# Loading, splitting and multiplying the final adjacency piece of each chunk in four parts, with new landing semaphores and per-part counts

A Trainium2 kernel in raw Bass, reviewed for correctness before it was run.

## The reference

~~~python
import numpy as np
import jax
import jax.numpy as jnp
def _softmax(x, axis=-1):
    return jax.nn.softmax(x, axis=axis)
def _gelu(x):
    return jax.nn.gelu(x, approximate=True)
def _silu(x):
    return jax.nn.silu(x)
def _sigmoid(x):
    return jax.nn.sigmoid(x)
def _layernorm(x, axis=-1, eps=1e-05):
    m = jnp.mean(x, axis=axis, keepdims=True)
    v = jnp.var(x, axis=axis, keepdims=True)
    return (x - m) / jnp.sqrt(v + eps)
def _scatter_add(tgt, idx, src, axis=0):
    return tgt.at[idx].add(src)
def _segment_sum(src, seg, n):
    return jax.ops.segment_sum(src, seg, n)
kernel_name = 'mk_adj_preln_d1_adj_r2_30725a'
def setup_inputs(seed: int=0):
    np.random.seed(seed)
    _w = jnp.asarray
    def _rec_inputs():
        import jax
        import jax.numpy as jnp
        _gk = jax.random.key(seed)
        x = -0.0005207 + 1.001 * jax.random.normal(jax.random.fold_in(_gk, 1), (8192, 128), jnp.float32)
        _a = jax.random.bernoulli(jax.random.fold_in(_gk, 2), 0.00195312, (8192, 8192))
        _a = jnp.logical_or(_a, jnp.swapaxes(_a, -1, -2))
        _a = jnp.logical_or(_a, jnp.eye(8192, dtype=bool))
        _af = _a.astype(jnp.float32)
        _af = _af * jax.random.uniform(jax.random.fold_in(_gk, 3), (8192, 8192), jnp.float32, 0.05, 1)
        adj = _af
        return (x, adj)
    x, adj = _rec_inputs()
    def _L0_gnn_setup():
        import jax, jax.numpy as jnp
        import numpy as np
        ALPHA = 0.1
        N, F = (8192, 128)
        key = jax.random.key(seed)
        k1, k2, k3 = jax.random.split(key, 3)
        x = jax.random.normal(k1, (N, F), dtype=jnp.float32)
        adj = jax.random.uniform(k2, (N, N), dtype=jnp.float32)
        h = jax.random.normal(k3, (N, F), dtype=jnp.float32)
        return {'x': x, 'adj': adj, 'h': h}
    _L0_gnn_all = _L0_gnn_setup()
    _L0_gnn_in = {k: v for k, v in _L0_gnn_all.items() if k in ('h',)}
    del _L0_gnn_all
    return {'x': x, 'adj': adj, 'L0_gnn_h': _L0_gnn_in['h']}
def reference(x, adj, L0_gnn_h):
    import jax
    import jax.numpy as jnp
    def _L0_gnn_ref(x, adj, h):
        import jax, jax.numpy as jnp
        import numpy as np
        ALPHA = 0.1
        N, F = (8192, 128)
        return (1.0 - ALPHA) * (adj @ x) + ALPHA * h
    h = jnp.maximum(_layernorm(x, axis=-1), 0.0)
    x = x + _L0_gnn_ref(h, adj, L0_gnn_h)
    return x
_drawn_inputs = setup_inputs
def setup_inputs(seed=0):
    import zlib
    import numpy as np
    out = dict(_drawn_inputs(seed))
    spreads = {}
    factors = {'L0_gnn_h': 3.787}
    for name, (base, spread) in spreads.items():
        noise = np.random.default_rng([zlib.crc32(name.encode()), seed]).standard_normal(out[name].shape)
        drawn = base * np.exp(spread * noise) if base else spread * noise
        out[name] = jnp.asarray(drawn.astype(out[name].dtype))
    for name, factor in factors.items():
        out[name] = (out[name] * factor).astype(out[name].dtype)
    return out
~~~

## The kernel before

This version passed the check below.

~~~python
from contextlib import ExitStack
import concourse.bass as bass
from concourse import mybir
N, F = 8192, 128
P = 128
BLOCKS = N // P
CHUNK_BLOCKS = 4
COLS = CHUNK_BLOCKS * P
CHUNKS = BLOCKS // CHUNK_BLOCKS
PIECE_BLOCKS = 4
PIECES = BLOCKS // PIECE_BLOCKS
PIECE = PIECE_BLOCKS * COLS
ALPHA = 0.1
EPS = 1e-5
LOOP_CHUNKS = 3
LOOPS = (CHUNKS - 1) // LOOP_CHUNKS
LOOP_PIECES = LOOP_CHUNKS * PIECES
BANKS = 3
RAW_SLOTS, SPLIT_SLOTS = 6, 3
assert 1 + LOOPS * LOOP_CHUNKS == CHUNKS and LOOP_CHUNKS % BANKS == 0
assert LOOP_PIECES % RAW_SLOTS == 0 and LOOP_PIECES % SPLIT_SLOTS == 0
GROUP_SIZES = [4, 4, 8, 8, 16, 16, 8]
GROUPS = [(sum(GROUP_SIZES[:g]), sum(GROUP_SIZES[:g + 1])) for g in range(len(GROUP_SIZES))]
X_BEFORE_PIECE = {0: [0], 1: [1, 2], 2: [3], 3: [4], 4: [5], 5: [6]}
LOAD_H0_AT = 6
STORE_AT = 9
COPY_X_AT = 6
TRANSPOSE_AT = 8
RESIDUAL_AT = 12
FINISH_AT = 1
def build(nc, x, adj, h0, out):
    fp32, fp32r = mybir.dt.float32, mybir.dt.float32r
    ALU = mybir.AluOpType
    ACT = mybir.ActivationFunctionType
    ctx = ExitStack()
    with ctx:
        def sb(name, shape, dt=fp32):
            return ctx.enter_context(nc.sbuf_tensor(name, shape, dt))
        def ps(name, shape):
            return ctx.enter_context(nc.psum_tensor(name, shape, fp32))
        def sem(name):
            return ctx.enter_context(nc.semaphore(name))
        x_sb = sb("x_sb", [P, BLOCKS, F])
        h_hi = sb("h_hi", [P, BLOCKS, F], fp32r)
        h_lo = sb("h_lo", [P, BLOCKS, F], fp32r)
        raw = sb("raw", [P, RAW_SLOTS, PIECE])
        h0_sb = sb("h0_sb", [P, COLS])
        x_chunk = sb("x_chunk", [P, CHUNK_BLOCKS, F])
        residual = sb("residual", [P, COLS])
        finished = sb("finished", [P, COLS])
        ident = sb("ident", [P, P])
        stats = sb("stats", [P, BLOCKS, 6])
        mean_var = sb("mean_var", [P, BLOCKS, 2])
        var_eps = sb("var_eps", [P, BLOCKS])
        std = sb("std", [P, BLOCKS])
        rstd = sb("rstd", [P, BLOCKS])
        newton = sb("newton", [P, BLOCKS])
        shift = sb("shift", [P, BLOCKS])
        with nc.sbuf_tensor("h_full", [P, BLOCKS, F], fp32) as h_full:
            pass
        a_hi = sb("a_hi", [P, SPLIT_SLOTS, PIECE], fp32r)
        a_lo = sb("a_lo", [P, SPLIT_SLOTS, PIECE], fp32r)
        acc = ps("acc", [P, BANKS, COLS])
        x_t = ps("x_t", [P, COLS])
        x_landed = [sem(f"x_landed{g}") for g in range(len(GROUPS))]
        raw_landed = [sem(f"raw_landed{s}") for s in range(RAW_SLOTS)]
        h0_landed = sem("h0_landed")
        stored = sem("stored")
        ident_zero = sem("ident_zero")
        ident_ready = sem("ident_ready")
        var_ready = sem("var_ready")
        std_ready = sem("std_ready")
        scale_ready = sem("scale_ready")
        h_full_ready = sem("h_full_ready")
        h_hi_ready = sem("h_hi_ready")
        h_lo_ready = sem("h_lo_ready")
        hi_ready = sem("hi_ready")
        lo_ready = sem("lo_ready")
        piece_used = sem("piece_used")
        x_chunk_ready = sem("x_chunk_ready")
        x_t_ready = sem("x_t_ready")
        residual_ready = sem("residual_ready")
        finished_ready = sem("finished_ready")
        dve_step = sem("dve_step")
        def raw_slot(local):
            return local % RAW_SLOTS
        def raw_turn(i, local):
            return i * (LOOP_PIECES // RAW_SLOTS) + local // RAW_SLOTS
        def pieces_through(i, local):
            return i * LOOP_PIECES + (local + 1)
        def split_through(i, local):
            return i * LOOP_PIECES + (local + 1 - PIECES)
        def chunk_pieces(j):
            return [(p, j * PIECES + p) for p in range(PIECES)]
        x_v = x.rearrange("(p b) f -> p b f", b=BLOCKS)
        block = ctx.enter_context(nc.Block())
        @block.sync
        def _(sp):
            def load_piece(i, c, p, local):
                before = local - RAW_SLOTS
                if before >= PIECES:
                    sp.wait_ge(lo_ready, split_through(i, before))
                elif before >= 0:
                    sp.wait_ge(piece_used, pieces_through(i, before))
                sp.dma_start(raw[:, raw_slot(local), :],
                             adj[c, p, :, :]).then_inc(raw_landed[raw_slot(local)], 16)
            for p, local in chunk_pieces(0):
                for g in X_BEFORE_PIECE.get(p, []):
                    a, b = GROUPS[g]
                    sp.dma_start(x_sb[:, a:b, :], x_v[:, a:b, :]).then_inc(x_landed[g], 16)
                load_piece(0, 0, p, local)
                if p == LOAD_H0_AT:
                    sp.dma_start(h0_sb[:, :], h0[0, :, :]).then_inc(h0_landed, 16)
            with sp.Fori(0, LOOPS) as i:
                for j in range(1, LOOP_CHUNKS + 1):
                    c = i * LOOP_CHUNKS + j
                    for p, local in chunk_pieces(j):
                        load_piece(i, c, p, local)
                        if p == LOAD_H0_AT:
                            sp.wait_ge(residual_ready, c)
                            sp.dma_start(h0_sb[:, :], h0[c, :, :]).then_inc(h0_landed, 16)
                        if p == STORE_AT:
                            sp.wait_ge(finished_ready, c)
                            sp.dma_start(out[c - 1, :, :], finished[:, :]).then_inc(stored, 16)
            sp.wait_ge(finished_ready, CHUNKS)
            sp.dma_start(out[CHUNKS - 1, :, :], finished[:, :]).then_inc(stored, 16)
            sp.wait_ge(stored, 16 * CHUNKS)
        @block.gpsimd
        def _(pool):
            nc.gpsimd.memset(ident[:, :], 0.0).then_inc(ident_zero, 1)
            pool.wait_ge(ident_zero, 1)
            nc.gpsimd.affine_select(out=ident[:, :], in_=ident[:, :], compare_op=ALU.not_equal, fill=1.0,
                                    base=0, pattern=[[-1, P]], channel_multiplier=1).then_inc(ident_ready, 1)
        @block.scalar
        def _(act):
            def normalise(g):
                a, b = GROUPS[g]
                act.wait_ge(var_ready, g + 1)
                nc.scalar.activation(std[:, a:b], var_eps[:, a:b], ACT.Sqrt).then_inc(std_ready, 1)
                act.wait_ge(scale_ready, g + 1)
                for k in range(a, b):
                    last = nc.scalar.activation(h_full[:, k, :], x_sb[:, k, :], ACT.Relu,
                                                bias=shift[:, k:k + 1], scale=rstd[:, k:k + 1])
                last.then_inc(h_full_ready, 1)
            def high_h(g):
                a, b = GROUPS[g]
                act.wait_ge(h_full_ready, g + 1)
                nc.scalar.activation(h_hi[:, a:b, :], h_full[:, a:b, :], ACT.Copy).then_inc(h_hi_ready, 1)
            for g in range(len(GROUPS)):
                normalise(g)
                if g:
                    high_h(g - 1)
            high_h(len(GROUPS) - 1)
            nc.scalar.activation(x_chunk[:, :, :], x_sb[:, 0:CHUNK_BLOCKS, :], ACT.Copy).then_inc(x_chunk_ready, 1)
            act.wait_ge(h_lo_ready, len(GROUPS))
            with act.Fori(0, LOOPS) as i:
                for j in range(1, LOOP_CHUNKS + 1):
                    c = i * LOOP_CHUNKS + j
                    for p, local in chunk_pieces(j):
                        act.wait_ge(raw_landed[raw_slot(local)], raw_turn(i, local) * 16 + 16)
                        act.wait_ge(piece_used, pieces_through(i, local - SPLIT_SLOTS))
                        nc.scalar.activation(a_hi[:, local % SPLIT_SLOTS, :], raw[:, raw_slot(local), :],
                                             ACT.Copy).then_inc(hi_ready, 1)
                        if p == COPY_X_AT:
                            act.wait_ge(x_t_ready, c)
                            act.wait_ge(residual_ready, c)
                            nc.scalar.activation(x_chunk[:, :, :],
                                                 x_sb[:, bass.ds(c * CHUNK_BLOCKS, CHUNK_BLOCKS), :],
                                                 ACT.Copy).then_inc(x_chunk_ready, 1)
        @block.vector
        def _(dve):
            steps = [0]
            def link(instruction):
                steps[0] += 1
                instruction.then_inc(dve_step, 1)
                dve.wait_ge(dve_step, steps[0])
            def statistics(g):
                a, b = GROUPS[g]
                dve.wait_ge(x_landed[g], 16)
                for k in range(a, b):
                    last = nc.vector.bn_stats(stats[:, k, :], x_sb[:, k, :])
                link(last)
                for k in range(a, b):
                    last = nc.vector.bn_aggr(mean_var[:, k, :], stats[:, k, :])
                link(last)
                v, r, n = var_eps[:, a:b], rstd[:, a:b], newton[:, a:b]
                nc.vector.tensor_scalar(v, mean_var[:, a:b, 1], EPS, None, ALU.add).then_inc(var_ready, 1)
                dve.wait_ge(std_ready, g + 1)
                link(nc.vector.reciprocal(r, std[:, a:b]))
                link(nc.vector.tensor_tensor(n, r, r, ALU.mult))
                link(nc.vector.tensor_tensor(n, n, v, ALU.mult))
                link(nc.vector.tensor_scalar(n, n, -0.5, 1.5, ALU.mult, ALU.add))
                link(nc.vector.tensor_tensor(r, r, n, ALU.mult))
                nc.vector.scalar_tensor_tensor(out=shift[:, a:b], in0=mean_var[:, a:b, 0], scalar=-1.0,
                                               in1=r, op0=ALU.mult, op1=ALU.mult).then_inc(scale_ready, 1)
            def low_h(g):
                a, b = GROUPS[g]
                dve.wait_ge(h_hi_ready, g + 1)
                nc.vector.tensor_tensor(h_lo[:, a:b, :], h_full[:, a:b, :],
                                        h_hi[:, a:b, :].bitcast(fp32), ALU.subtract).then_inc(h_lo_ready, 1)
            def add_residual(c):
                dve.wait_ge(h0_landed, c * 16 + 16)
                dve.wait_ge(x_t_ready, c + 1)
                nc.vector.scalar_tensor_tensor(out=residual[:, :], in0=h0_sb[:, :], scalar=ALPHA, in1=x_t[:, :],
                                               op0=ALU.mult, op1=ALU.add).then_inc(residual_ready, 1)
            def finish(c, bank):
                dve.wait_ge(piece_used, c * PIECES)
                dve.wait_ge(residual_ready, c)
                nc.vector.scalar_tensor_tensor(out=finished[:, :], in0=acc[:, bank, :], scalar=1.0 - ALPHA,
                                               in1=residual[:, :], op0=ALU.mult,
                                               op1=ALU.add).then_inc(finished_ready, 1)
            for g in range(len(GROUPS)):
                statistics(g)
                if g >= 2:
                    low_h(g - 2)
            low_h(len(GROUPS) - 2)
            low_h(len(GROUPS) - 1)
            add_residual(0)
            with dve.Fori(0, LOOPS) as i:
                for j in range(1, LOOP_CHUNKS + 1):
                    c = i * LOOP_CHUNKS + j
                    for p, local in chunk_pieces(j):
                        dve.wait_ge(hi_ready, split_through(i, local))
                        dve.wait_ge(piece_used, pieces_through(i, local - SPLIT_SLOTS))
                        low = nc.vector.tensor_tensor(a_lo[:, local % SPLIT_SLOTS, :], raw[:, raw_slot(local), :],
                                                      a_hi[:, local % SPLIT_SLOTS, :].bitcast(fp32), ALU.subtract)
                        low.then_inc(lo_ready, 1)
                        if p == FINISH_AT:
                            if j > 1:
                                dve.wait_ge(stored, (c - 1) * 16)
                            finish(c, (j - 1) % BANKS)
                        if p == RESIDUAL_AT:
                            dve.wait_ge(finished_ready, c)
                            add_residual(c)
            dve.wait_ge(stored, 16 * (CHUNKS - 1))
            finish(CHUNKS, (CHUNKS - 1) % BANKS)
        @block.tensor
        def _(pe):
            def transpose_x(c):
                pe.wait_ge(x_chunk_ready, c + 1)
                for j in range(CHUNK_BLOCKS):
                    last = nc.tensor.transpose(x_t[:, j * P:(j + 1) * P], x_chunk[:, j, :], ident[:, :])
                last.then_inc(x_t_ready, 1)
            group_of = {a // PIECE_BLOCKS: g for g, (a, _) in enumerate(GROUPS)}
            for p, local in chunk_pieces(0):
                if p in group_of:
                    pe.wait_ge(h_full_ready, group_of[p] + 1)
                pe.wait_ge(raw_landed[raw_slot(local)], 16 * raw_turn(0, local) + 16)
                for b in range(PIECE_BLOCKS):
                    k = p * PIECE_BLOCKS + b
                    last = nc.tensor.matmul(acc[:, 0, :], h_full[:, k, :],
                                            raw[:, raw_slot(local), b * COLS:(b + 1) * COLS],
                                            start=(k == 0), stop=(k == BLOCKS - 1))
                last.then_inc(piece_used, 1)
            pe.wait_ge(ident_ready, 1)
            transpose_x(0)
            pe.wait_ge(h_lo_ready, len(GROUPS))
            with pe.Fori(0, LOOPS) as i:
                for j in range(1, LOOP_CHUNKS + 1):
                    c = i * LOOP_CHUNKS + j
                    bank = acc[:, j % BANKS, :]
                    for p, local in chunk_pieces(j):
                        hi, lo = a_hi[:, local % SPLIT_SLOTS, :], a_lo[:, local % SPLIT_SLOTS, :]
                        blocks = [(p * PIECE_BLOCKS + b, slice(b * COLS, (b + 1) * COLS))
                                  for b in range(PIECE_BLOCKS)]
                        pe.wait_ge(hi_ready, split_through(i, local))
                        for k, cols in blocks:
                            nc.tensor.matmul(bank, h_hi[:, k, :], hi[:, cols], start=(k == 0), stop=False)
                            nc.tensor.matmul(bank, h_lo[:, k, :], hi[:, cols], start=False, stop=False)
                        pe.wait_ge(lo_ready, split_through(i, local))
                        for k, cols in blocks:
                            last = nc.tensor.matmul(bank, h_hi[:, k, :], lo[:, cols],
                                                    start=False, stop=(k == BLOCKS - 1))
                        last.then_inc(piece_used, 1)
                        if p == TRANSPOSE_AT:
                            transpose_x(c)
def kernel(x, adj, L0_gnn_h):
    import numpy as np
    import concourse.bacc as bacc
    from concourse.bass_utils import run_bass_kernel_spmd
    x, adj, h0 = np.asarray(x), np.asarray(adj), np.asarray(L0_gnn_h)
    adj_t = np.ascontiguousarray(
        adj.reshape(P, CHUNKS, CHUNK_BLOCKS, P, PIECES, PIECE_BLOCKS).transpose(1, 4, 3, 5, 2, 0)
    ).reshape(CHUNKS, PIECES, P, PIECE)
    h0_t = np.ascontiguousarray(
        h0.reshape(P, CHUNKS, CHUNK_BLOCKS, F).transpose(1, 3, 2, 0)).reshape(CHUNKS, F, COLS)
    arrays = {"x_dram": np.ascontiguousarray(x), "adj_dram": adj_t, "h0_dram": h0_t}
    nc = bacc.Bacc("TRN2", target_bir_lowering=False, num_devices=1)
    ins = [nc.dram_tensor(name, a.shape, mybir.dt.from_np(a.dtype), kind="ExternalInput").ap()
           for name, a in arrays.items()]
    out = nc.dram_tensor("out_dram", (CHUNKS, F, COLS), mybir.dt.float32, kind="ExternalOutput").ap()
    build(nc, *ins, out)
    result = run_bass_kernel_spmd(nc, [arrays], core_ids=[0]).results[0]["out_dram"]
    return np.ascontiguousarray(
        result.reshape(CHUNKS, F, CHUNK_BLOCKS, P).transpose(3, 0, 2, 1)).reshape(N, F)
~~~

## The change

The last piece of every 512-column chunk is cut into four 512-column parts. Its DMA, high split, low split and matmuls can then follow one another at a finer grain, so less work remains after the final bytes land. The other fifteen pieces stay whole. Each part of the last piece gets its own landing semaphore, and `hi_ready` and `lo_ready` now count parts instead of pieces, while `piece_used` still counts pieces.

~~~diff
--- before.py
+++ after.py
@@ -9,8 +9,10 @@
 CHUNKS = BLOCKS // CHUNK_BLOCKS
 PIECE_BLOCKS = 4
 PIECES = BLOCKS // PIECE_BLOCKS
 PIECE = PIECE_BLOCKS * COLS
+LAST = PIECES - 1
+PARTS = [PIECE_BLOCKS if p == LAST else 1 for p in range(PIECES)]
 ALPHA = 0.1
 EPS = 1e-5
 LOOP_CHUNKS = 3
 LOOPS = (CHUNKS - 1) // LOOP_CHUNKS
@@ -63,8 +65,9 @@
         acc = ps("acc", [P, BANKS, COLS])
         x_t = ps("x_t", [P, COLS])
         x_landed = [sem(f"x_landed{g}") for g in range(len(GROUPS))]
         raw_landed = [sem(f"raw_landed{s}") for s in range(RAW_SLOTS)]
+        last_landed = [sem(f"last_landed{q}") for q in range(PARTS[LAST])]
         h0_landed = sem("h0_landed")
         stored = sem("stored")
         ident_zero = sem("ident_zero")
         ident_ready = sem("ident_ready")
@@ -83,14 +86,26 @@
         finished_ready = sem("finished_ready")
         dve_step = sem("dve_step")
         def raw_slot(local):
             return local % RAW_SLOTS
-        def raw_turn(i, local):
-            return i * (LOOP_PIECES // RAW_SLOTS) + local // RAW_SLOTS
+        def landed(i, local, part):
+            if local % PIECES == LAST:
+                return last_landed[part], i * (16 * LOOP_CHUNKS) + 16 * (local // PIECES + 1)
+            slot = raw_slot(local)
+            turns = [n for n in range(slot, PIECES + LOOP_PIECES, RAW_SLOTS) if n % PIECES != LAST]
+            in_loop = sum(PIECES <= n for n in turns)
+            return raw_landed[slot], i * (16 * in_loop) + 16 * sum(n <= local for n in turns)
         def pieces_through(i, local):
             return i * LOOP_PIECES + (local + 1)
-        def split_through(i, local):
-            return i * LOOP_PIECES + (local + 1 - PIECES)
+        def parts_through(i, local, part):
+            full, p = (local - PIECES) // PIECES, local % PIECES
+            return i * (LOOP_CHUNKS * sum(PARTS)) + (full * sum(PARTS) + sum(PARTS[:p]) + part + 1)
+        def part_blocks(p, part):
+            n = PIECE_BLOCKS // PARTS[p]
+            return range(part * n, part * n + n)
+        def part_cols(p, part):
+            n = PIECE // PARTS[p]
+            return slice(part * n, part * n + n)
         def chunk_pieces(j):
             return [(p, j * PIECES + p) for p in range(PIECES)]
         x_v = x.rearrange("(p b) f -> p b f", b=BLOCKS)
         block = ctx.enter_context(nc.Block())
@@ -98,13 +113,15 @@
         def _(sp):
             def load_piece(i, c, p, local):
                 before = local - RAW_SLOTS
                 if before >= PIECES:
-                    sp.wait_ge(lo_ready, split_through(i, before))
+                    sp.wait_ge(lo_ready, parts_through(i, before, PARTS[before % PIECES] - 1))
                 elif before >= 0:
                     sp.wait_ge(piece_used, pieces_through(i, before))
-                sp.dma_start(raw[:, raw_slot(local), :],
-                             adj[c, p, :, :]).then_inc(raw_landed[raw_slot(local)], 16)
+                for part in range(PARTS[p]):
+                    cols = part_cols(p, part)
+                    sp.dma_start(raw[:, raw_slot(local), cols],
+                                 adj[c, p, :, cols]).then_inc(landed(i, local, part)[0], 16)
             for p, local in chunk_pieces(0):
                 for g in X_BEFORE_PIECE.get(p, []):
                     a, b = GROUPS[g]
                     sp.dma_start(x_sb[:, a:b, :], x_v[:, a:b, :]).then_inc(x_landed[g], 16)
@@ -156,12 +173,14 @@
             with act.Fori(0, LOOPS) as i:
                 for j in range(1, LOOP_CHUNKS + 1):
                     c = i * LOOP_CHUNKS + j
                     for p, local in chunk_pieces(j):
-                        act.wait_ge(raw_landed[raw_slot(local)], raw_turn(i, local) * 16 + 16)
                         act.wait_ge(piece_used, pieces_through(i, local - SPLIT_SLOTS))
-                        nc.scalar.activation(a_hi[:, local % SPLIT_SLOTS, :], raw[:, raw_slot(local), :],
-                                             ACT.Copy).then_inc(hi_ready, 1)
+                        for part in range(PARTS[p]):
+                            cols = part_cols(p, part)
+                            act.wait_ge(*landed(i, local, part))
+                            nc.scalar.activation(a_hi[:, local % SPLIT_SLOTS, cols],
+                                                 raw[:, raw_slot(local), cols], ACT.Copy).then_inc(hi_ready, 1)
                         if p == COPY_X_AT:
                             act.wait_ge(x_t_ready, c)
                             act.wait_ge(residual_ready, c)
                             nc.scalar.activation(x_chunk[:, :, :],
@@ -219,13 +238,16 @@
             with dve.Fori(0, LOOPS) as i:
                 for j in range(1, LOOP_CHUNKS + 1):
                     c = i * LOOP_CHUNKS + j
                     for p, local in chunk_pieces(j):
-                        dve.wait_ge(hi_ready, split_through(i, local))
                         dve.wait_ge(piece_used, pieces_through(i, local - SPLIT_SLOTS))
-                        low = nc.vector.tensor_tensor(a_lo[:, local % SPLIT_SLOTS, :], raw[:, raw_slot(local), :],
-                                                      a_hi[:, local % SPLIT_SLOTS, :].bitcast(fp32), ALU.subtract)
-                        low.then_inc(lo_ready, 1)
+                        for part in range(PARTS[p]):
+                            cols = part_cols(p, part)
+                            dve.wait_ge(hi_ready, parts_through(i, local, part))
+                            nc.vector.tensor_tensor(a_lo[:, local % SPLIT_SLOTS, cols],
+                                                    raw[:, raw_slot(local), cols],
+                                                    a_hi[:, local % SPLIT_SLOTS, cols].bitcast(fp32),
+                                                    ALU.subtract).then_inc(lo_ready, 1)
                         if p == FINISH_AT:
                             if j > 1:
                                 dve.wait_ge(stored, (c - 1) * 16)
                             finish(c, (j - 1) % BANKS)
@@ -244,14 +266,15 @@
             group_of = {a // PIECE_BLOCKS: g for g, (a, _) in enumerate(GROUPS)}
             for p, local in chunk_pieces(0):
                 if p in group_of:
                     pe.wait_ge(h_full_ready, group_of[p] + 1)
-                pe.wait_ge(raw_landed[raw_slot(local)], 16 * raw_turn(0, local) + 16)
-                for b in range(PIECE_BLOCKS):
-                    k = p * PIECE_BLOCKS + b
-                    last = nc.tensor.matmul(acc[:, 0, :], h_full[:, k, :],
-                                            raw[:, raw_slot(local), b * COLS:(b + 1) * COLS],
-                                            start=(k == 0), stop=(k == BLOCKS - 1))
+                for part in range(PARTS[p]):
+                    pe.wait_ge(*landed(0, local, part))
+                    for b in part_blocks(p, part):
+                        k = p * PIECE_BLOCKS + b
+                        last = nc.tensor.matmul(acc[:, 0, :], h_full[:, k, :],
+                                                raw[:, raw_slot(local), b * COLS:(b + 1) * COLS],
+                                                start=(k == 0), stop=(k == BLOCKS - 1))
                 last.then_inc(piece_used, 1)
             pe.wait_ge(ident_ready, 1)
             transpose_x(0)
             pe.wait_ge(h_lo_ready, len(GROUPS))
@@ -260,18 +283,19 @@
                     c = i * LOOP_CHUNKS + j
                     bank = acc[:, j % BANKS, :]
                     for p, local in chunk_pieces(j):
                         hi, lo = a_hi[:, local % SPLIT_SLOTS, :], a_lo[:, local % SPLIT_SLOTS, :]
-                        blocks = [(p * PIECE_BLOCKS + b, slice(b * COLS, (b + 1) * COLS))
-                                  for b in range(PIECE_BLOCKS)]
-                        pe.wait_ge(hi_ready, split_through(i, local))
-                        for k, cols in blocks:
-                            nc.tensor.matmul(bank, h_hi[:, k, :], hi[:, cols], start=(k == 0), stop=False)
-                            nc.tensor.matmul(bank, h_lo[:, k, :], hi[:, cols], start=False, stop=False)
-                        pe.wait_ge(lo_ready, split_through(i, local))
-                        for k, cols in blocks:
-                            last = nc.tensor.matmul(bank, h_hi[:, k, :], lo[:, cols],
-                                                    start=False, stop=(k == BLOCKS - 1))
+                        for part in range(PARTS[p]):
+                            blocks = [(p * PIECE_BLOCKS + b, slice(b * COLS, (b + 1) * COLS))
+                                      for b in part_blocks(p, part)]
+                            pe.wait_ge(hi_ready, parts_through(i, local, part))
+                            for k, cols in blocks:
+                                nc.tensor.matmul(bank, h_hi[:, k, :], hi[:, cols], start=(k == 0), stop=False)
+                                nc.tensor.matmul(bank, h_lo[:, k, :], hi[:, cols], start=False, stop=False)
+                            pe.wait_ge(lo_ready, parts_through(i, local, part))
+                            for k, cols in blocks:
+                                last = nc.tensor.matmul(bank, h_hi[:, k, :], lo[:, cols],
+                                                        start=False, stop=(k == BLOCKS - 1))
                         last.then_inc(piece_used, 1)
                         if p == TRANSPOSE_AT:
                             transpose_x(c)
 def kernel(x, adj, L0_gnn_h):
~~~

## The check

The check is the build for the chip, then a run in the instruction-level simulator with its race detector on. The run must end, and the outputs must be finite and agree with the reference within bounds. The ways it can end:

A. it passes
B. a data race: two accesses to the same memory (SBUF, PSUM or DRAM) that nothing orders, a PSUM bank conflict among them
C. a semaphore race: a wait that different increments can meet, or an increment or clear that is not ordered with a wait and can change what the wait sees
D. deadlock or hang: instructions wait on each other for ever, whether the build finds the cycle, the simulator stops, or the run times out
E. NaN or inf turns up in an output or on the way
F. wrong values: finite, but they differ from the reference by more than the check allows
G. a read of memory that was never written or still holds another tile's data, or an access out of bounds
H. the build refuses the kernel: no space, an operand or instruction that the hardware rules do not allow, or a check of the builder such as low-precision accumulation
I. the chip stops the program with an error

## The review, before the run

The numbers in play are 16 pieces per chunk, `PARTS` = fifteen ones and a four (sum 19), 3 chunks per trip, 5 trips, 6 raw slots and 3 split slots.

**Landing counts (`landed`), the place that deserves the least trust.** Last pieces sit at locals 15, 31, 47 and 63, in slots 3, 1, 5 and 3. They no longer increment `raw_landed`.
- Slot 3 keeps 3, 9 | 21, 27, 33, 39, 45, 51, 57, so `in_loop` is 7. Trip 0 ends at 9 turns. Trip 1, local 21, waits for 112 + 48 = 160, the tenth turn, which is correct.
- Slot 1 keeps 1, 7, 13 | 19, 25, 37, 43, 49, 55, 61, and `in_loop` is again 7. Local 37 waits for 96, the sixth turn.
- Slot 5 keeps 5, 11 | 17, 23, 29, 35, 41, 53, 59, also 7. Slots 0, 2 and 4 hold no last piece and keep 8 per trip.
- The pattern repeats because 48 is a multiple of both 6 and 16.
- `last_landed[part]` expects 16 at local 15, then `i*48` + 32, 48, 64. Trip 1, local 31, gives 80, the fifth chunk.

**Two DMAs in flight on one semaphore.** The Trainium skill's page "DMA: Bandwidth & Descriptors" warns that a shared count can be filled by a later transfer. Here the four parts use four semaphores. The next increment of `last_landed[q]` comes 16 pieces later, behind a wait on `lo_ready` for local+10 (or `piece_used` at a trip start), which follows ACT's wait. The first is local 31: it waits for DVE's piece 25, which needed `piece_used` ≥ 23, so PE's chunk-0 waits are past. Ordered.

**`hi_ready` / `lo_ready`.** ACT and DVE each add 57 per trip. `parts_through` yields 57i + 19·full + sum(PARTS[:p]) + part + 1. The last piece of a chunk counts 16 to 19, and the next chunk starts at 20. Single-engine, in-order increments.

**Raw slot reuse.** Local 37 overwrites local 31's slot and waits for `parts_through(0, 31, 3)` = 19, all four parts. DVE's low split needs ACT's part first, so ACT's reads are covered. Locals 16 to 21 wait on `piece_used` for 10 to 15, whose increment follows the final part.

**Split slots and the `h_full` alias.** `a_hi` lies over bytes 0–24 KiB of `h_full`, and `a_lo` starts at 24 KiB. Local 16 writes `a_hi` slot 1 (blocks 16–31) after 14 pieces. Local 17 writes slot 2 (blocks 32–47) after 15. Local 18 writes slot 0 of both after 16. ACT and DVE both keep `wait_ge(piece_used, pieces_through(i, local - SPLIT_SLOTS))` before the part loop, so moving this wait ahead of the landing wait loses nothing.

**PSUM.** `start=(k == 0)` occurs only at piece 0, which has one part. `stop` occurs at k = 63, the last low matmul of the fourth part. Only one accumulation group is open in a bank, so the Trainium skill's PSUM rule that a first matmul clears the whole bank's bits does no harm. `finish` still hangs on `piece_used` at 16c; the total is 16 + 240 = 256.

**Deadlock.** SP issues the four part DMAs without waits between them. ACT's parts need only landings and a free split slot, DVE's need ACT, PE's need both. No backward edge is added. `raw_turn` and `split_through` have no remaining callers.

**`finished` reuse at j = 1.** This is unchanged: no `stored` wait stands there. Whole-piece loads issued later on the same SP queue, and waited for by ACT before `hi_ready`, still lie between that store and `finish`. The version that passed had the same path.

**Shapes and numerics.** `part_cols(15, part)` is 512 columns and matches `part_blocks` and the `b*COLS` matmul slices. The four parts cover 0–2047. The `bitcast` slice matches. The host layout is untouched, and only the summation order in the last piece changes.

**Build.** There are four more semaphores, about 35 in total. SP evaluates the count expression from `landed` and discards it, which is harmless.

Chances: A 93%, B 2%, C 1.5%, D 1%, E 0.3%, F 0.7%, G 0.5%, H 0.8%, I 0.2%.
Forecast: A

## The result

The version passed the check.

## Why

The pass is shown. The orderings below are read from the code.

**Landing thresholds.** The last pieces, locals 15, 31, 47 and 63, no longer increment `raw_landed`. `landed` therefore leaves them out with `if n % PIECES != LAST`. Slots 3, 1 and 5 keep seven loop increments per trip, and slots 0, 2 and 4 keep eight.

In trip 0, local 21 is the third increment on slot 3, after locals 3 and 9, so its wait is for 48. Keeping the old `raw_turn` there would have asked for 16 * (21 // 6) + 16 = 64. The fourth increment comes from local 27, whose load waits on `lo_ready` for local 21. SP, DVE and ACT would then wait in a ring (not run).

**Four part loads in flight.** SP issues the four DMAs of a last piece with no wait between them. `last_landed[part]` gives each its own counter. The next increments are at locals 31, 47 and 63, whose loads wait on `lo_ready` for locals 25, 41 and 57. Those waits lie behind the previous chunk's landing waits: PE's through `piece_used` for local 31 of trip 0, ACT's in its own order for the others and for local 31 of later trips.

One shared counter would have let another part's engine completions fill the threshold of part 0 (not run).

**Part counts.** ACT and DVE each add 15 + 4 = 19 per chunk and 57 per trip, the stride in `parts_through`. Local 37 reuses the raw slot of local 31 and waits with `PARTS[before % PIECES] - 1`, that is for `lo_ready` of 19. With part 0 there the wait would be 16. Local 37 writes the whole slot, so it could have overwritten columns that ACT or DVE still had to read (not run).

**Piece counts.** `last.then_inc(piece_used, 1)` stands after the part loop on PE, in chunk 0 and in the loop. It stays at one per piece, 16 per chunk and 256 in all. Among the things that rest on it:
- The split-slot waits `pieces_through(i, local - SPLIT_SLOTS)`, which also guard the space that `h_full` gave up.
- The raw reuse at locals 16 to 21.
- `finish`, which waits for `c * PIECES`.

An increment inside the part loop would have given 19 per chunk, and these waits would have passed early (not run).

**Inside a last piece.** ACT, DVE and PE can work on different parts of one slot at once. `part_cols(15, part)` is columns 512·part to 512·part + 511, and block `b` of that part reads the same range. PE waits for both `hi_ready` and `lo_ready` of the part it reads.

**PSUM.** `start=(k == 0)` falls only in piece 0, and `stop` only on block 63. Cutting the last piece changes the order of the sum and opens no second group.

**Moved wait.** ACT now waits on `piece_used` before the landing semaphore. Both must still hold before the write. The earlier wait concerns local - 3, which does not depend on this piece's load.

**What is not settled.** At j = 1, `finish` has no `stored` wait before it rewrites `finished`. The earlier version has the same lines and also passed, but nothing shown says which ordering the race detector credits there. The overlay addresses of `a_hi` and `a_lo` on `h_full` are inferred from allocation order. Neither time nor error size is shown.

## On a chip

A simulator pass leaves open the reuse of `finished` at j = 1, which has no completion wait on the store and seems to lean on later loads from the same queue having landed. The Trainium skill's page "DMA: Bandwidth & Descriptors" says that, within one queue of one engine, a later descriptor's completion means an earlier one has finished reading. That supports the reuse where both transfers use the same engines, but no run on a chip is shown, nor whether the cut last piece saves time.

## The review in hindsight

The forecast was right. The deciding step was the recount of `raw_landed` with the last pieces taken out, slot by slot: "Slot 3 keeps 3, 9 | 21, 27, 33, 39, 45, 51, 57, so `in_loop` is 7". It was checked across a trip boundary, where a wrong stride would have shown. The check that local 37 waits for 19, all four parts, closed the other main risk.

Two places were loose. On `last_landed` the review allowed for a wait on "`piece_used` at a trip start". That branch of `load_piece` serves locals 6 to 15 in chunk 0 and, in the loop, only locals 16 to 21, so no last piece in the loop ever takes it. The conclusion stands, since locals 31, 47 and 63 all wait on `lo_ready`.

For `finished` at j = 1 the review mostly leaned on the earlier pass. It named the later loads on the SP queue but did not say why their landing shows that the store has finished reading, which is the step the argument needs.

## What to carry to other kernels

When some transfers move from a rotating set of semaphores to their own, recount every remaining threshold with those transfers left out, slot by slot and across a trip boundary. When a unit of work is cut into parts, decide for each semaphore whether it counts parts or whole units, and check that a wait guarding reuse of the buffer names the final part. Give each part that is in flight at the same time its own DMA semaphore, because completions of one transfer can fill a count meant for another.
